# Pool engine filler instructions between the record-scatter DMAs of `pool_records`

A Trainium2 kernel in raw Bass, reviewed for correctness before it was run.

## The reference

~~~python
import numpy as np
import jax
import jax.numpy as jnp
def _softmax(x, axis=-1):
    return jax.nn.softmax(x, axis=axis)
def _gelu(x):
    return jax.nn.gelu(x, approximate=True)
def _silu(x):
    return jax.nn.silu(x)
def _sigmoid(x):
    return jax.nn.sigmoid(x)
def _layernorm(x, axis=-1, eps=1e-05):
    m = jnp.mean(x, axis=axis, keepdims=True)
    v = jnp.var(x, axis=axis, keepdims=True)
    return (x - m) / jnp.sqrt(v + eps)
def _scatter_add(tgt, idx, src, axis=0):
    return tgt.at[idx].add(src)
def _segment_sum(src, seg, n):
    return jax.ops.segment_sum(src, seg, n)
kernel_name = 'mk_gnn_resnorm_d4_gnn_r32_e615af'
def setup_inputs(seed: int=0):
    np.random.seed(seed)
    _w = jnp.asarray
    def _rec_inputs():
        import jax
        import jax.numpy as jnp
        _gk = jax.random.key(seed)
        x = -0.000202 + 1 * jax.random.normal(jax.random.fold_in(_gk, 1), (3125, 64), jnp.float32)
        _s = jax.random.randint(jax.random.fold_in(_gk, 2), (25000,), 0, 3125, jnp.int32)
        _d = jax.random.randint(jax.random.fold_in(_gk, 3), (25000,), 0, 3125, jnp.int32)
        _loop = jnp.arange(3125, dtype=jnp.int32)
        src = jnp.concatenate([_s, _d, _loop])
        dst = jnp.concatenate([_d, _s, _loop])
        _o = jnp.argsort(dst, stable=True)
        src = src[_o]
        dst = dst[_o]
        edge_attr_32 = 0.000196303 + 1.00016 * jax.random.normal(jax.random.fold_in(_gk, 12), (53125, 32), jnp.float32)
        edge_type_3 = jax.random.randint(jax.random.fold_in(_gk, 14), (53125,), 0, 3, jnp.int32)
        edge_weight = jax.random.uniform(jax.random.fold_in(_gk, 15), (53125,), jnp.float32, 0.0, 0.999998)
        return (x, src, dst, edge_attr_32, edge_type_3, edge_weight)
    x, src, dst, edge_attr_32, edge_type_3, edge_weight = _rec_inputs()
    def _L0_gnn_setup():
        import jax, jax.numpy as jnp
        import numpy as np
        N_NODES = 3125
        N_EDGES = 50000
        C = 64
        L = 3
        BN_EPS = 1e-05
        def _bn(h, g, b):
            return g * (h * (1.0 / np.sqrt(1.0 + BN_EPS))) + b
        key = jax.random.key(seed)
        ks = jax.random.split(key, 16)
        x = jax.random.normal(ks[0], (N_NODES, C), dtype=jnp.float32)
        edge_index = jax.random.randint(ks[1], (2, N_EDGES), 0, N_NODES, dtype=jnp.int32)
        s = 1.0 / np.sqrt(C)
        W1 = jax.random.normal(ks[2], (L, C, C), dtype=jnp.float32) * s
        b1 = jnp.zeros((L, C), dtype=jnp.float32)
        g1 = jnp.ones((L, C), dtype=jnp.float32)
        be1 = jnp.zeros((L, C), dtype=jnp.float32)
        W2 = jax.random.normal(ks[3], (L, C, C), dtype=jnp.float32) * s
        b2 = jnp.zeros((L, C), dtype=jnp.float32)
        g2 = jnp.ones((L, C), dtype=jnp.float32)
        be2 = jnp.zeros((L, C), dtype=jnp.float32)
        bn_g = jnp.ones((L, C), dtype=jnp.float32)
        bn_be = jnp.zeros((L, C), dtype=jnp.float32)
        eps = jnp.zeros((L,), dtype=jnp.float32)
        return {'x': x, 'edge_index': edge_index, 'eps': eps, 'W1': W1, 'b1': b1, 'g1': g1, 'be1': be1, 'W2': W2, 'b2': b2, 'g2': g2, 'be2': be2, 'bn_g': bn_g, 'bn_be': bn_be}
    _L0_gnn_all = _L0_gnn_setup()
    _L0_gnn_in = {k: v for k, v in _L0_gnn_all.items() if k in ('eps', 'W1', 'b1', 'g1', 'be1', 'W2', 'b2', 'g2', 'be2', 'bn_g', 'bn_be')}
    del _L0_gnn_all
    def _L1_gnn_setup():
        import jax, jax.numpy as jnp
        import numpy as np
        N_NODES = 50000
        N_EDGES = 25000
        F_X = 64
        F_E = 32
        H = 128
        F_OUT = 64
        def scatter_mean(vals, idx, num_segments):
            s = jax.ops.segment_sum(vals, idx, num_segments=num_segments)
            cnt = jax.ops.segment_sum(jnp.ones((vals.shape[0],), dtype=vals.dtype), idx, num_segments=num_segments)
            return s / jnp.maximum(cnt, 1.0)[:, None]
        key = jax.random.key(seed)
        ks = jax.random.split(key, 12)
        x = jax.random.normal(ks[0], (N_NODES, F_X), dtype=jnp.float32)
        edge_index = jax.random.randint(ks[1], (2, N_EDGES), 0, N_NODES)
        edge_attr = jax.random.normal(ks[2], (N_EDGES, F_E), dtype=jnp.float32)
        def lin(k, fan_in, fan_out):
            kw, kb = jax.random.split(k)
            bound = 1.0 / np.sqrt(fan_in)
            W = jax.random.uniform(kw, (fan_in, fan_out), minval=-bound, maxval=bound, dtype=jnp.float32)
            b = jax.random.uniform(kb, (fan_out,), minval=-bound, maxval=bound, dtype=jnp.float32)
            return (W, b)
        W1, b1 = lin(ks[3], F_X + F_E, H)
        W2, b2 = lin(ks[4], H, F_OUT)
        W3, b3 = lin(ks[5], F_X + F_OUT, H)
        W4, b4 = lin(ks[6], H, F_OUT)
        return {'x': x, 'edge_index': edge_index, 'edge_attr': edge_attr, 'W1': W1, 'b1': b1, 'W2': W2, 'b2': b2, 'W3': W3, 'b3': b3, 'W4': W4, 'b4': b4}
    _L1_gnn_all = _L1_gnn_setup()
    _L1_gnn_in = {k: v for k, v in _L1_gnn_all.items() if k in ('W1', 'b1', 'W2', 'b2', 'W3', 'b3', 'W4', 'b4')}
    del _L1_gnn_all
    def _L2_gnn_setup():
        import jax, jax.numpy as jnp
        import numpy as np
        N, E, D_IN, HEAD, HD = (3125, 50000, 64, 4, 16)
        REL = 64
        NEG_SLOPE = 0.01
        key = jax.random.key(seed)
        ks = jax.random.split(key, 8)
        init = lambda k, shape, fan: jax.random.normal(k, shape, jnp.float32) / np.sqrt(fan)
        return {'x': jax.random.normal(ks[0], (N, D_IN), jnp.float32), 'src': jax.random.randint(ks[1], (E,), 0, N), 'dst': jax.random.randint(ks[2], (E,), 0, N), 'Wl': init(ks[3], (D_IN, HEAD * HD), D_IN), 'bl': jnp.zeros((HEAD * HD,), jnp.float32), 'Wa': init(ks[4], (2 * HD, 1), 2 * HD), 'ba': jnp.zeros((1,), jnp.float32), 'Wd': init(ks[5], (D_IN, REL), D_IN), 'bd': jnp.zeros((REL,), jnp.float32), 'Wf': init(ks[6], (3 * REL, 1), 3 * REL), 'bf': jnp.zeros((1,), jnp.float32)}
    _L2_gnn_all = _L2_gnn_setup()
    _L2_gnn_in = {k: v for k, v in _L2_gnn_all.items() if k in ('Wl', 'bl', 'Wa', 'ba', 'Wd', 'bd', 'Wf', 'bf')}
    del _L2_gnn_all
    def _L3_gnn_setup():
        import jax, jax.numpy as jnp
        import numpy as np
        N_NODES = 50000
        N_EDGES = 25000
        D = 64
        N_REL = 3
        BN_EPS = 1e-05
        key = jax.random.key(seed)
        ks = jax.random.split(key, 6)
        h = jax.random.normal(ks[0], (N_NODES, D), dtype=jnp.float32)
        src = jax.random.randint(ks[1], (N_EDGES,), 0, N_NODES, dtype=jnp.int32)
        dst = jax.random.randint(ks[2], (N_EDGES,), 0, N_NODES, dtype=jnp.int32)
        rel_type = jax.random.randint(ks[3], (N_EDGES,), 0, N_REL, dtype=jnp.int32)
        norm = jax.random.uniform(ks[4], (N_EDGES,), dtype=jnp.float32)
        weight = jax.random.normal(ks[5], (N_REL, D, D), dtype=jnp.float32) * (2.0 / D) ** 0.5
        gamma = jnp.ones((D,), dtype=jnp.float32)
        beta = jnp.zeros((D,), dtype=jnp.float32)
        return {'h': h, 'src': src, 'dst': dst, 'rel_type': rel_type, 'norm': norm, 'weight': weight, 'gamma': gamma, 'beta': beta}
    _L3_gnn_all = _L3_gnn_setup()
    _L3_gnn_in = {k: v for k, v in _L3_gnn_all.items() if k in ('weight', 'gamma', 'beta')}
    del _L3_gnn_all
    return {'x': x, 'src': src, 'dst': dst, 'edge_attr_32': edge_attr_32, 'edge_type_3': edge_type_3, 'edge_weight': edge_weight, 'L0_gnn_eps': _L0_gnn_in['eps'], 'L0_gnn_W1': _L0_gnn_in['W1'], 'L0_gnn_b1': _L0_gnn_in['b1'], 'L0_gnn_g1': _L0_gnn_in['g1'], 'L0_gnn_be1': _L0_gnn_in['be1'], 'L0_gnn_W2': _L0_gnn_in['W2'], 'L0_gnn_b2': _L0_gnn_in['b2'], 'L0_gnn_g2': _L0_gnn_in['g2'], 'L0_gnn_be2': _L0_gnn_in['be2'], 'L0_gnn_bn_g': _L0_gnn_in['bn_g'], 'L0_gnn_bn_be': _L0_gnn_in['bn_be'], 'L1_gnn_W1': _L1_gnn_in['W1'], 'L1_gnn_b1': _L1_gnn_in['b1'], 'L1_gnn_W2': _L1_gnn_in['W2'], 'L1_gnn_b2': _L1_gnn_in['b2'], 'L1_gnn_W3': _L1_gnn_in['W3'], 'L1_gnn_b3': _L1_gnn_in['b3'], 'L1_gnn_W4': _L1_gnn_in['W4'], 'L1_gnn_b4': _L1_gnn_in['b4'], 'L2_gnn_Wl': _L2_gnn_in['Wl'], 'L2_gnn_bl': _L2_gnn_in['bl'], 'L2_gnn_Wa': _L2_gnn_in['Wa'], 'L2_gnn_ba': _L2_gnn_in['ba'], 'L2_gnn_Wd': _L2_gnn_in['Wd'], 'L2_gnn_bd': _L2_gnn_in['bd'], 'L2_gnn_Wf': _L2_gnn_in['Wf'], 'L2_gnn_bf': _L2_gnn_in['bf'], 'L3_gnn_weight': _L3_gnn_in['weight'], 'L3_gnn_gamma': _L3_gnn_in['gamma'], 'L3_gnn_beta': _L3_gnn_in['beta']}
def reference(x, src, dst, edge_attr_32, edge_type_3, edge_weight, L0_gnn_eps, L0_gnn_W1, L0_gnn_b1, L0_gnn_g1, L0_gnn_be1, L0_gnn_W2, L0_gnn_b2, L0_gnn_g2, L0_gnn_be2, L0_gnn_bn_g, L0_gnn_bn_be, L1_gnn_W1, L1_gnn_b1, L1_gnn_W2, L1_gnn_b2, L1_gnn_W3, L1_gnn_b3, L1_gnn_W4, L1_gnn_b4, L2_gnn_Wl, L2_gnn_bl, L2_gnn_Wa, L2_gnn_ba, L2_gnn_Wd, L2_gnn_bd, L2_gnn_Wf, L2_gnn_bf, L3_gnn_weight, L3_gnn_gamma, L3_gnn_beta):
    import jax
    import jax.numpy as jnp
    def _L0_gnn_ref(x, edge_index, eps, W1, b1, g1, be1, W2, b2, g2, be2, bn_g, bn_be):
        import jax, jax.numpy as jnp
        import numpy as np
        N_NODES = 3125
        N_EDGES = 50000
        C = 64
        L = 3
        BN_EPS = 1e-05
        def _bn(h, g, b):
            return g * (h * (1.0 / np.sqrt(1.0 + BN_EPS))) + b
        src, dst = (edge_index[0], edge_index[1])
        for i in range(L):
            agg = jax.ops.segment_sum(x[src], dst, num_segments=N_NODES)
            h = (1.0 + eps[i]) * x + agg
            h = jax.nn.relu(_bn(h @ W1[i] + b1[i], g1[i], be1[i]))
            h = jax.nn.relu(_bn(h @ W2[i] + b2[i], g2[i], be2[i]))
            x = _bn(h, bn_g[i], bn_be[i])
            if i < L - 1:
                x = jax.nn.relu(x)
        return x
    def _L1_gnn_ref(x, edge_index, edge_attr, W1, b1, W2, b2, W3, b3, W4, b4):
        import jax, jax.numpy as jnp
        import numpy as np
        N_NODES = 50000
        N_EDGES = 25000
        F_X = 64
        F_E = 32
        H = 128
        F_OUT = 64
        def scatter_mean(vals, idx, num_segments):
            s = jax.ops.segment_sum(vals, idx, num_segments=num_segments)
            cnt = jax.ops.segment_sum(jnp.ones((vals.shape[0],), dtype=vals.dtype), idx, num_segments=num_segments)
            return s / jnp.maximum(cnt, 1.0)[:, None]
        row, col = (edge_index[0], edge_index[1])
        h = jnp.concatenate([x[row], edge_attr], axis=1)
        h = jax.nn.relu(h @ W1 + b1)
        h = h @ W2 + b2
        agg = scatter_mean(h, col, x.shape[0])
        g = jnp.concatenate([x, agg], axis=1)
        g = jax.nn.relu(g @ W3 + b3)
        return g @ W4 + b4
    def _L2_gnn_ref(x, src, dst, Wl, bl, Wa, ba, Wd, bd, Wf, bf):
        import jax, jax.numpy as jnp
        import numpy as np
        N, E, D_IN, HEAD, HD = (3125, 50000, 64, 4, 16)
        REL = 64
        NEG_SLOPE = 0.01
        hx = x @ Wd + bd
        hs, hd_ = (hx[src], hx[dst])
        e = jnp.tanh(jnp.concatenate([hs, hd_, hs - hd_], axis=-1) @ Wf + bf)
        sign = jnp.sign(e)
        h = (x @ Wl + bl).reshape(N, HEAD, HD)
        sf = sign[:, :, None] * h[src]
        z = jnp.concatenate([sf, h[dst]], axis=-1)
        alpha = jax.nn.leaky_relu(jnp.squeeze(z @ Wa + ba, -1), NEG_SLOPE)
        amax = jax.ops.segment_max(alpha, dst, num_segments=N)
        amax = jnp.where(jnp.isfinite(amax), amax, 0.0)
        aexp = jnp.exp(alpha - amax[dst])
        denom = jax.ops.segment_sum(aexp, dst, num_segments=N)
        num = jax.ops.segment_sum(aexp[:, :, None] * sf, dst, num_segments=N)
        out = num / jnp.maximum(denom, 1e-16)[:, :, None]
        return out.reshape(N, HEAD * HD)
    def _L3_gnn_ref(h, src, dst, rel_type, norm, weight, gamma, beta):
        import jax, jax.numpy as jnp
        import numpy as np
        N_NODES = 50000
        N_EDGES = 25000
        D = 64
        N_REL = 3
        BN_EPS = 1e-05
        proj = jnp.einsum('nd,rdo->rno', h, weight)
        msg = proj[rel_type, src] * norm[:, None]
        Swh = jax.ops.segment_sum(msg, dst, num_segments=h.shape[0])
        mean = jnp.mean(h, axis=0)
        var = jnp.mean((h - mean) ** 2, axis=0)
        h_bn = (h - mean) * jax.lax.rsqrt(var + BN_EPS) * gamma + beta
        return jax.nn.relu(h_bn + Swh)
    edge_index = jnp.stack([src, dst])
    x = _layernorm(x + _L0_gnn_ref(x, edge_index, L0_gnn_eps, L0_gnn_W1, L0_gnn_b1, L0_gnn_g1, L0_gnn_be1, L0_gnn_W2, L0_gnn_b2, L0_gnn_g2, L0_gnn_be2, L0_gnn_bn_g, L0_gnn_bn_be), axis=-1)
    x = _layernorm(x + _L1_gnn_ref(x, edge_index, edge_attr_32, L1_gnn_W1, L1_gnn_b1, L1_gnn_W2, L1_gnn_b2, L1_gnn_W3, L1_gnn_b3, L1_gnn_W4, L1_gnn_b4), axis=-1)
    x = _layernorm(x + _L2_gnn_ref(x, src, dst, L2_gnn_Wl, L2_gnn_bl, L2_gnn_Wa, L2_gnn_ba, L2_gnn_Wd, L2_gnn_bd, L2_gnn_Wf, L2_gnn_bf), axis=-1)
    x = _layernorm(x + _L3_gnn_ref(x, src, dst, edge_type_3, edge_weight, L3_gnn_weight, L3_gnn_gamma, L3_gnn_beta), axis=-1)
    return x
_drawn_inputs = setup_inputs
def setup_inputs(seed=0):
    import zlib
    import numpy as np
    out = dict(_drawn_inputs(seed))
    spreads = {'L0_gnn_eps': (0.0, 0.597),
     'L0_gnn_b1': (0.0, 0.1),
     'L0_gnn_g1': (1.0, 0.2),
     'L0_gnn_be1': (0.0, 0.1),
     'L0_gnn_b2': (0.0, 0.1),
     'L0_gnn_g2': (1.0, 0.2),
     'L0_gnn_be2': (0.0, 0.1),
     'L0_gnn_bn_g': (1.0, 0.2),
     'L0_gnn_bn_be': (0.0, 0.1),
     'L2_gnn_bl': (0.0, 0.1),
     'L2_gnn_bd': (0.0, 0.1),
     'L3_gnn_gamma': (1.0, 0.2),
     'L3_gnn_beta': (0.0, 0.539)}
    factors = {'edge_attr_32': 3.594, 'L1_gnn_b1': 6.529, 'L1_gnn_b2': 3.251, 'L2_gnn_Wa': 4.845}
    for name, (base, spread) in spreads.items():
        noise = np.random.default_rng([zlib.crc32(name.encode()), seed]).standard_normal(out[name].shape)
        drawn = base * np.exp(spread * noise) if base else spread * noise
        out[name] = jnp.asarray(drawn.astype(out[name].dtype))
    for name, factor in factors.items():
        out[name] = (out[name] * factor).astype(out[name].dtype)
    return out
~~~

## The kernel before

This version passed the check below.

Parts that the change does not touch are left out, as marked.

~~~python
import math
from contextlib import ExitStack, contextmanager
import concourse.bass as bass
from concourse import mybir
from concourse.alu_op_type import AluOpType as ALU
F32 = mybir.dt.float32
I32 = mybir.dt.int32
BF16 = mybir.dt.bfloat16
F16 = mybir.dt.float16
U16 = mybir.dt.uint16
ACT = mybir.ActivationFunctionType
AX = mybir.AxisListType.X
N = 3125
C = 64
E_EDGES = 53125
FE = 32
HID = 128
HEADS, HD = 4, 16
RELS = 3
TILE = 128
WIN = 32
NP_, NT = 125, 25
BANK = 512
STEP = BANK - WIN
NB = -(-N // STEP)
HALF = 8
BODY = 2 * HALF
T_GIVEN = -(-E_EDGES // (TILE * BODY)) * BODY
BLOCKS = -(-N // WIN)
T_SORTED = -(-(T_GIVEN + BLOCKS) // BODY) * BODY
CH = 4
NCH = -(-NT // CH)
ROW2 = C + 2 * HEADS + 2
FAR = 1 << 20
BIG = 1.0e30
NEG_SLOPE = 0.01
BN_C = 1.0 / (1.0 + 1e-05) ** 0.5
N_LOADS = 20
N_CONSTS = 11
ARENA = 35200
NA = 9
NH = 8
SLOTS = 128
SB = NT + 1
BLOCK_ROWS = SLOTS * SB
REC = 4 + FE
QUARTER = T_GIVEN // 4
CHUNK = 13
RANKED = (QUARTER, T_GIVEN - QUARTER)
MAGIC = 12582912.0
PIECES = 3
YP = PIECES * C + 4
# ... lines 53 to 103 left out
def build(nc, I, out):
    def dram(name, shape, dt=F32):
        return nc.dram_tensor(name, shape, dt, kind="Internal").ap()
# ... lines 107 to 123 left out
    with ExitStack() as ctx:
        def sb(name, shape, dt=F32):
            return ctx.enter_context(nc.sbuf_tensor(name, shape, dt))
        TM = T_SORTED
# ... lines 128 to 156 left out
        stat = sb("stat", [NP_, 4, NT])
        bnst = sb("bnst", [C, 8])
        bn_sum = sb("bn_sum", [C, NCH])
        ps = ctx.enter_context(nc.psum_tensor("ps", [128, 8 * BANK], F32))
# ... lines 161 to 243 left out
        UW = C + HEADS + 1
# ... lines 245 to 264 left out
        NK = SB * HEADS
        ROW = C + HEADS
# ... lines 267 to 345 left out
        START = ("rank_in", "padded", "params", "consts", "dve", "ranked", "counted", "flag", "filed0", "filed1")
        sems = {name: ctx.enter_context(nc.semaphore(name)) for name in START}
        by_branch = []
        branch_sems = {}
        def sem(name):
            if name in sems:
                return sems[name]
            if name not in branch_sems:
                if len(branch_sems) == len(by_branch):
                    by_branch.append(ctx.enter_context(nc.semaphore(f"branch{len(by_branch)}")))
# ... lines 356 to 364 left out
        PARTS = ((0, 16), (16, NT))
# ... lines 366 to 370 left out
        V, A, M = nc.vector, nc.scalar.activation, nc.tensor.matmul
# ... lines 372 to 406 left out
        def pool_start(pool):
            g = nc.gpsimd
            g.memset(padding, 0.0).then_inc(sem("consts"), 1)
            pool.wait_ge(sem("consts"), 1)
# ... lines 411 to 648 left out
        def pool_gather(pool, E, s, table, width):
            with pool.Fori(0, E.rounds) as i:
                for h in range(2):
                    pool.wait_ge(sem(f"staged{h}"), E.staged(s, i))
                    pool.sem_inc(sem("gather_started"), 1)
                    for k in range(HALF):
                        nc.gpsimd.indirect_dma_start(
                            out=rows[:, h, k, 0:width], out_offset=None, in_=table,
                            in_offset=bass.IndirectOffsetOnAxis(ap=stage[:, h, k:k + 1], axis=0))\
# ... lines 658 to 1366 left out
        def pool_va(pool, E):
# ... lines 1368 to 1370 left out
            for c in range(E.nc):
                nc.gpsimd.indirect_dma_start(
                    out=winv[0:E.ch, c, :], out_offset=None, in_=va_tab,
                    in_offset=bass.IndirectOffsetOnAxis(ap=base_i[0:E.ch, c:c + 1], axis=0))\
# ... lines 1375 to 1510 left out
        PAIRS = [(c, j) for c in range(NCH) for j in range(0, chunk(c), 2)]
# ... lines 1512 to 1552 left out
        def act_rel(act, E):
# ... lines 1554 to 1568 left out
            act.wait_ge(sem("bn_mean"), 1)
            A(y1[0:C, 0:N], xt[:, :], ACT.Square, bias=bnst[:, 1:2], accum_out=bnst[:, 2:3])\
                .then_inc(sem("bn_square"), 1)
            act.wait_ge(sem("bn_var"), 1)
            A(bnst[:, 4:5], bnst[:, 3:4], ACT.Sqrt).then_inc(sem("bn_sd"), 1)
            with act.Fori(0, E.rounds) as i:
                for h in range(2):
                    act.wait_ge(sem(f"scattered5{h}"), i + 2)
                    stage_next(5, rel_i, i, h)
            for step in range(NCH + 2):
                if step < NCH:
                    c = step
                    act.wait_ge(sem("hbn"), c + 1)
                    A(y1[0:C, cols(c)], y1[0:C, cols(c)], ACT.Relu, bias=bnst[:, 7:8])\
                        .then_inc(sem("relu_out"), 1)
                if step >= 2:
# ... lines 1585 to 1589 left out
        def dve_rel(dve, chain, E):
            dve.wait_ge(sem("back_ev"), 3 * NCH)
            chain(V.tensor_reduce(bnst[:, 0:1], xt[:, :], AX, ALU.add))
            V.tensor_scalar(bnst[:, 1:2], bnst[:, 0:1], -1.0 / N, None, ALU.mult).then_inc(sem("bn_mean"), 1)
            dve.wait_ge(sem("bn_square"), 1)
            V.tensor_scalar(bnst[:, 3:4], bnst[:, 2:3], 1.0 / N, 1e-05, ALU.mult, ALU.add)\
                .then_inc(sem("bn_var"), 1)
            dve.wait_ge(sem("bn_sd"), 1)
            chain(V.reciprocal(bnst[:, 5:6], bnst[:, 4:5]))
            chain(V.tensor_tensor(bnst[:, 6:7], bnst[:, 5:6], prm[0:C, P_GAMMA:P_GAMMA + 1], ALU.mult))
            V.scalar_tensor_tensor(out=bnst[:, 7:8], in0=bnst[:, 1:2], scalar=bnst[:, 6:7],
                                   in1=prm[0:C, P_BETA:P_BETA + 1], op0=ALU.mult, op1=ALU.add)\
                .then_inc(sem("bn_ready"), 1)
# ... lines 1603 to 1611 left out
            for step in range(NCH + 1):
                if step < NCH:
                    c = step
                    V.scalar_tensor_tensor(out=y1[0:C, cols(c)], in0=xt[:, cols(c)], scalar=bnst[:, 6:7],
                                           in1=agg[0:C, cols(c)], op0=ALU.mult, op1=ALU.add)\
                        .then_inc(sem("hbn"), 1)
# ... lines 1618 to 1642 left out
        TG = T_GIVEN
# ... lines 1644 to 1647 left out
        RECORD = 4 + FE
# ... lines 1649 to 1659 left out
        def dve_sort(dve, chain):
# ... lines 1661 to 1664 left out
            V.memset(empty_i[:, :, 1:2], FAR).then_inc(sem("empty_ready"), 1)
            chain(V.tensor_scalar(lower, iota_f[:, :], pidx_f[:, 0:1], None, ALU.is_gt))
            chain(V.tensor_scalar(blk_i, dst_i[:, 0:TG], WIN.bit_length() - 1, None, ALU.logical_shift_right))
            chain(V.tensor_copy(blk, blk_i))
            chain(V.memset(place, 0.0))
            chain(V.memset(rest[:, 840:850], 0.0))
            with chain.loop(BLOCKS, 13) as i:
                chain(V.tensor_scalar(member, blk, at_blk, None, ALU.is_equal))
                chain(V.tensor_tensor_scan(rank, member, member, 0.0, ALU.add, ALU.bypass))
                V.tensor_copy(held, rank[:, TG - 1:TG]).then_inc(sem("held"), 1)
                dve.wait_ge(sem("held_sums"), i + 1)
                chain(V.tensor_scalar(before, bank(0, 1), first, -1.0, ALU.add, ALU.add))
                chain(V.tensor_scalar(full, bank(0, 1, 1), float(TILE - 1), None, ALU.add))
                chain(V.tensor_scalar(rank, rank, before, None, ALU.add))
                chain(V.tensor_tensor(rank, rank, member, ALU.mult))
                chain(V.tensor_tensor(place, place, rank, ALU.add))
                chain(V.tensor_copy(full_i, full))
                chain(V.tensor_scalar(full_i, full_i, 7, None, ALU.logical_shift_right))
                chain(V.tensor_scalar(full_i, full_i, 7, None, ALU.logical_shift_left))
                chain(V.tensor_copy(full, full_i))
                chain(V.tensor_tensor(first, first, full, ALU.add))
                chain(V.tensor_scalar(at_blk, at_blk, 1.0, None, ALU.add))
            chain(V.tensor_scalar(spare, pidx_f[:, 0:1], float(T_SORTED * TILE), None, ALU.add))
            chain(V.tensor_scalar(member, blk, float(FAR // WIN), spare, ALU.is_equal, ALU.mult))
            chain(V.tensor_tensor(place, place, member, ALU.add))
            V.tensor_copy(place_i, place).then_inc(sem("places"), 1)
            E = ordered
            for c in range(E.nc):
                dve.wait_ge(sem("dst_tr"), c + 1)
                V.tensor_copy(dst_tm[0:E.ch, c, :], bank(3 + c % 2, TILE)[0:E.ch, :])\
                    .then_inc(sem("dst_tr_ev"), 1)
            dve.wait_ge(sem("dst_tr_ev"), E.nc)
            dve_min_max(dve, chain, E)
        def pe_sort(pe):
            pe.wait_ge(sem("fb_consts"), 3)
            pe.wait_ge(sem("empty_ready"), 1)
            with pe.Fori(0, BLOCKS) as i:
                pe.wait_ge(sem("held"), i + 1)
                M(bank(0, 1), lower, held, start=True, stop=True, skip_group_check=True)
                M(bank(0, 1, 1), ones[:, :], held, start=True, stop=True, skip_group_check=True)\
                    .then_inc(sem("held_sums"), 1)
            with pe.Fori(0, T_SORTED // HALF) as i:
                pe.wait_ge(sem("rec_back"), i * 16 + 16)
                for k in range(HALF):
                    ins = nc.tensor.transpose(bank(1 + k // 4, TILE, (k % 4) * TILE)[0:FE, :],
                                              rec[:, k, 4:RECORD], ident[:, :])
                ins.then_inc(sem("attr_tr"), 1)
            for c in range(ordered.nc):
                pe.wait_ge(sem("dst_back"), 1)
                if c >= 2:
                    pe.wait_ge(sem("dst_tr_ev"), c - 1)
                nc.tensor.transpose(bank(3 + c % 2, TILE)[0:ordered.ch, :],
                                    dst_f[:, c * ordered.ch:(c + 1) * ordered.ch], ident[:, :])\
                    .then_inc(sem("dst_tr"), 1)
        def act_sort(act):
            act.wait_ge(sem("consts"), N_CONSTS)
            act.wait_ge(sem("fb_consts"), 3)
            act.wait_ge(sem("edges_in"), 64)
            act.wait_ge(sem("places"), 1)
            act.sem_inc(sem("rec_free"), 1)
            with act.Fori(0, T_GIVEN // HALF) as i:
                act.wait_ge(sem("rec_free"), i + 1)
                eight = bass.ds(i * HALF, HALF)
                A(place_st, place_i[:, eight], ACT.Copy).then_inc(sem("rec_cols"), 1)
                for f, of in enumerate((src_i, dst_i, rel_i)):
                    A(rec_i[:, :, f], of[:, eight], ACT.Copy).then_inc(sem("rec_cols"), 1)
                A(rec[:, :, 3], wgt[:, eight], ACT.Copy).then_inc(sem("rec_cols"), 1)
            with act.Fori(0, T_SORTED // HALF) as i:
                act.wait_ge(sem("rec_back"), i * 16 + 16)
                eight = bass.ds(i * HALF, HALF)
                for f, to in enumerate((src_i, dst_i, rel_i)):
                    A(to[:, eight], rec_i[:, :, f], ACT.Copy)
                A(dst_f[:, eight], rec_i[:, :, 1], ACT.Copy)
                A(wgt[:, eight], rec[:, :, 3], ACT.Copy)
                act.wait_ge(sem("attr_tr"), i + 1)
                act.wait_ge(sem("attr_stored"), i * 16 + 16)
                A(attr_s, ps[0:FE, BANK:3 * BANK], ACT.Copy).then_inc(sem("attr_back"), 1)
            act.wait_ge(sem("attr_back"), T_SORTED // HALF + 1)
            act.wait_ge(sem("attr_stored"), 16 * (T_SORTED // HALF + 1))
            act.sem_inc(sem("dst_back"), 1)
        def sp_sort(sp):
            sp.wait_ge(sem("counted"), 4)
            sp.wait_ge(sem("padded"), 16 * NT + 16)
            for k in range(2):
                sp.wait_ge(sem(f"filed{k}"), 16 * CHUNK * len(range(k, QUARTER // CHUNK, 2)))
            sp.sem_inc(sem("fb_start"), 1)
            for to, of in ((src_i[:, 0:T_GIVEN], "src_e"), (dst_i[:, 0:T_GIVEN], "dst_e"),
                           (rel_i[:, 0:T_GIVEN], "rel_e"), (wgt[:, 0:T_GIVEN], "wgt_e")):
                sp.dma_start(to, I[of]).then_inc(sem("edges_in"), 16)
            sp.wait_ge(sem("empty_ready"), 1)
            with sp.Fori(0, T_SORTED // HALF + 1) as i:
                sp.dma_start(records[bass.ds(i * (HALF * TILE), HALF * TILE), :]
                             .rearrange("(k p) f -> p k f", p=TILE), empty).then_inc(sem("emptied"), 16)
            with sp.Fori(0, T_GIVEN // HALF) as i:
                sp.wait_ge(sem("rec_free"), i + 1)
                sp.dma_start(rec[:, :, 4:RECORD], I["attr_r"][bass.ds(i * (HALF * TILE), HALF * TILE), :]
                             .rearrange("(k p) f -> p k f", p=TILE)).then_inc(sem("rec_attr"), 16)
            sp.wait_ge(sem("rec_free"), T_GIVEN // HALF + 1)
            sp.sem_inc(sem("attr_back"), 1)
            sp.sem_inc(sem("attr_stored"), 16)
            with sp.Fori(0, T_SORTED // HALF) as i:
                at = sp.snap(i * (HALF * TILE), min_val=0, max_val=(T_SORTED - HALF) * TILE)
                sp.wait_ge(sem("attr_back"), i + 1)
                sp.dma_start(rec, records[bass.ds(at, HALF * TILE), :]
                             .rearrange("(k p) f -> p k f", p=TILE)).then_inc(sem("rec_back"), 16)
                sp.wait_ge(sem("attr_back"), i + 2)
                sp.sem_inc(sem("gather_started"), 1)
                sp.dma_start(attr_sorted[:, bass.ds(at, HALF * TILE)], attr_s)\
                    .then_inc(sem("attr_stored"), 16)
            sp.wait_ge(sem("attr_stored"), 16 * (T_SORTED // HALF + 1))
        def pool_sort(pool):
            g = nc.gpsimd
            pool.wait_ge(sem("fb_start"), 1)
            g.memset(src_i[:, T_GIVEN:TM + BODY], 0).then_inc(sem("fb_consts"), 1)
            g.memset(rel_i[:, T_GIVEN:TM + BODY], 0).then_inc(sem("fb_consts"), 1)
            g.memset(rows[:, :, :, C:C + 1], 1.0).then_inc(sem("fb_consts"), 1)
            pool.wait_ge(sem("emptied"), 16 * (T_SORTED // HALF + 1))
            with pool.Fori(0, T_GIVEN // HALF) as i:
                pool.wait_ge(sem("rec_attr"), i * 16 + 16)
                pool.wait_ge(sem("rec_cols"), i * 5 + 5)
                pool.sem_inc(sem("gather_started"), 1)
                for k in range(HALF):
                    nc.gpsimd.indirect_dma_start(
                        out=records, out_offset=bass.IndirectOffsetOnAxis(ap=place_st[:, k:k + 1], axis=0),
                        in_=rec[:, k, :], in_offset=None).then_inc(sem("scattered_rec"), 16)
                pool.wait_ge(sem("scattered_rec"), i * (16 * HALF) + 16 * HALF)
                pool.sem_inc(sem("rec_free"), 1)
        def fits(eng):
            eng.wait_ge(sem("flag"), 1)
            return eng.value_load(flag[0:1, 0:1], min_val=0, max_val=1)
        def sp_passes(sp, E):
            sp_gin(sp, E)
            sp_edge(sp, E)
            sp_att_tables(sp, E)
            sp_signs(sp, E)
            sp_va(sp, E)
            sp_soft(sp, E)
            sp_rel(sp, E)
            sp_out(sp)
        def pool_passes(pool, E):
            pool_gin(pool, E)
            pool_edge(pool, E)
            pool_att_tables(pool, E)
            pool_gather(pool, E, 4, att_tab, ROW2)
            pool_va(pool, E)
            pool_rel(pool, E)
        def act_passes(act, E):
            act_gin(act, E)
            act_edge(act, E)
            act_att_tables(act, E)
            act_signs(act, Chain(act, sem("act")), E)
            act_va(act, E)
            act_soft(act, E)
            act_rel(act, E)
        def dve_passes(dve, chain, E):
            dve_edges(dve, chain, E)
            dve_gin(dve, chain, E)
            dve_edge(dve, chain, E)
            dve_att_tables(dve, chain, E)
            dve_signs(dve, chain, E)
            dve_va(dve, chain, E)
            dve_soft(dve, chain, E)
            dve_rel(dve, chain, E)
        def pe_passes(pe, E):
            pe_edges(pe, E)
            pe_gin(pe, E)
            pe_edge(pe, E)
            pe_att_tables(pe, E)
            pe_signs(pe, E)
            pe_va(pe, E)
            pe_soft(pe, E)
            pe_rel(pe, E)
        def last_tile(d):
            return min((83 * d + 103) // 5, T_GIVEN - 1)
        def last_chunk(d):
            return last_tile(d) // CHUNK
        def groups(d):
            return [range(4 * g, min(4 * g + 4, SB)) for g in range(7)]
        def sb_tiles(g):
            return range(4 * g, min(4 * g + 4, NT))
        def pool_records(pool, part):
            if part == 0:
                pool.wait_ge(sem("ranked"), 3)
                pool.wait_ge(sem("padded"), 16 * NT + 16)
            else:
                pool.wait_ge(sem("places_made"), 1)
            for c in (range(QUARTER // CHUNK), range(QUARTER // CHUNK, T_GIVEN // CHUNK))[part]:
                if part:
                    pool.wait_ge(sem(f"rec_in{((c + 1) * CHUNK - 1) // QUARTER}"), 16)
                if c >= 2:
                    pool.wait_ge(sem(f"filed{c % 2}"), 16 * CHUNK * (c // 2))
                for t in range(c * CHUNK, (c + 1) * CHUNK):
                    nc.gpsimd.indirect_dma_start(
                        out=recs, out_offset=bass.IndirectOffsetOnAxis(ap=slot_row[:, t:t + 1], axis=0),
                        in_=rec_in[:, t, :], in_offset=None).then_inc(sem(f"filed{c % 2}"), 16)
        OPEN = 4
        READY = 5 * CH
        LAST_E1 = 40
        DEGREES = 36
        STEPS = 26 * 2 + NT + 6
        LN1_AT = 26 * 2 + NT - 1 - 12 + 5
        PX_AT = 26 * 2 + NT
        def at_step(l, p):
            return p + 1 if l == 0 else 26 * l + max(p, OPEN - 1)
        def block_at_place(l, p):
            return NT - 1 - p if l == 2 else p
        def placed(l, g):
            return [p for p in range(NT) if at_step(l, p) == g]
        def tail_at(l, g, part):
            for i in range(NCH):
                c = NCH - 1 - i if l == 2 else i
                p = NT - 1 - tiles(c)[0] if l == 2 else tiles(c)[-1]
                if at_step(l, p) + (1 if l == 0 else 2) + part == g:
                    return i, c
            return None, None
        def sp_shadow(sp):
            for q in range(1, 4):
                if q == 2:
                    sp.wait_ge(sem("places_made"), 1)
                sp_quarter(sp, q)
            sp.wait_ge(sem("weights_made"), 7)
            for to, of in ((w3_rows[C:C + 1, :], b23[:, :]), (watt[C + 1:C + 2, :], batt[:, :]),
                           (xt_rows[C + 1:C + 2, :], ones[0:NT, 0:NP_]), (w1a_rows[C + 1:C + 2, :], I["b1_row"])):
                sp.dma_start(to, of).then_inc(sem("rows_in"), 16)
            ahead = 0
            for step in range(NT + 1):
                if step < NT:
                    d = step
                    for c in range(max(0, last_chunk(d) - 1), last_chunk(d) + 1):
                        sp.wait_ge(sem(f"filed{c % 2}"), 16 * CHUNK * (c // 2 + 1))
                    if d >= 2:
                        sp.wait_ge(sem("ids_made"), d - 1)
                        sp.wait_ge(sem("attr_packed"), d - 1)
                    sp.dma_start(recd[d % 2], block_rows(d)).then_inc(sem(f"block_in{d % 2}"), 16)
                    filed = (last_chunk(d) + 1) * CHUNK * REC
                    while ahead < NA and ahead + 2 <= d and (ahead + 1) * NT * SLOTS // 2 <= filed:
                        sp.wait_ge(sem(f"adj_stored{ahead % 2}"), 16 * ((d - 2 - ahead % 2) // 2 + 1))
                        sp_adjacency(sp, ahead)
                        ahead += 1
                if step >= 1:
                    d = step - 1
                    sp.wait_ge(sem("adj_made"), 7 * d + 7)
                    sp.dma_start(adj_out[d], adj[d % 2].rearrange("p s n -> p (s n)"))\
                        .then_inc(sem(f"adj_stored{d % 2}"), 16)
                    sp.wait_ge(sem("hot"), 7 * d + 7)
                    sp.dma_start(hot_out[d], hot_d[d % 2].rearrange("p j n -> p (j n)"))\
                        .then_inc(sem(f"hot_stored{d % 2}"), 16)
                    sp.wait_ge(sem("ids_turned"), d + 1)
                    sp.dma_start(ids_out[d].rearrange("k (j e) -> (k j) e", e=SLOTS), idrow[d % 2])\
                        .then_inc(sem(f"ids_stored{d % 2}"), 16)
                    if d < NT - 1:
                        sp_e1(sp, d)
                if step >= 2:
                    sp_segments(sp, step - 2)
            sp_segments(sp, NT - 1)
            for half in range(2):
                sp.wait_ge(sem(f"adj_stored{half}"), 16 * (NT // 2 + 1 - half))
            for b in range(ahead, NT):
                if b >= NA:
                    sp.wait_ge(sem("z_mm"), NT + b - NA + 1)
                sp_adjacency(sp, b)
            sp_e1(sp, NT - 1)
            sp_degrees(sp)
            for b in reversed(range(NT - NA)):
                sp.wait_ge(sem("z_mm"), 2 * NT + (NT - 1 - b) - NA + 1)
                sp_adjacency(sp, b)
        def sp_segments(sp, d):
            sp.wait_ge(sem("seg_made"), d + 1)
            for k in range(HEADS):
                sp.dma_start(seg_out[d, k * SB:(k + 1) * SB, :], seg[d % 2]).then_inc(sem(f"seg_stored{d % 2}"), 16)
        def sp_adjacency(sp, b):
            sp.dma_start(adj_in[b % NA].rearrange("p s n -> p (s n)"), adj_out[b]).then_inc(sem(f"adj_back{b % NA}"), 16)
        def adj_landed(l, b):
            if l == 1:
                return 16 * (b // NA + 1)
            top = max(e for e in range(NT) if e % NA == b % NA)
            return 16 * (top // NA + 1 + (top - b) // NA)
        def sp_e1(sp, d):
            for half, (a, b) in enumerate(((0, 16), (16, SB))):
                sp.wait_ge(sem("e1_made"), 8 * d + ((4, 8) if d < NT - 1 else (4, 7))[half])
                sp.dma_start(e1_out[d][:, a * HID:b * HID], e1_buf[:, a * HID:b * HID])\
                    .then_inc(sem(f"e1_stored{half}"), 16)
        def dve_shadow(dve, chain):
            chain(V.tensor_scalar(block_at, iota_f[:, 0:NT], float(NP_), None, ALU.mult))
            chain(V.tensor_scalar(eps1[:, :], prm[:, P_EPS:P_EPS + 3], 1.0, None, ALU.add))
            for k in range(2):
                chain(V.memset(yp[k][:, :, PIECES * C:YP], 1.0))
            for c in range(NCH):
                dve_left(dve, -1, c, c)
                dve_low(dve, -1, c, c)
            for step in range(STEPS):
                if step < NT:
                    d = step
                    dve.wait_ge(sem(f"block_in{d % 2}"), 16 * (d // 2 + 1))
                    if d >= 2:
                        dve.wait_ge(sem("turned"), d - 1)
                    got = recd[d % 2].rearrange("p (j f) -> p j f", f=REC)
                    got_i = recd[d % 2].bitcast(I32).rearrange("p (j f) -> p j f", f=REC)
                    ids = idt[d % 2]
                    at = -float(NP_ * d)
                    V.tensor_tensor(ids[:, 1, 0:NT], got_i[:, 0:NT, 0], block_at, ALU.subtract)
                    V.tensor_scalar(ids[:, 1, NT:SB], got_i[:, NT:SB, 0], at, None, ALU.add)
                    chain(V.tensor_scalar(ids[:, 0, :], got_i[:, :, 1], at, 511.0, ALU.add, ALU.min))
                    chain(V.tensor_scalar(ids[:, 1, :], ids[:, 1, :], 511.0, None, ALU.min))
                    V.scalar_tensor_tensor(out=ids[:, 2, :], in0=got_i[:, :, 2], scalar=128.0, in1=ids[:, 1, :],
                                           op0=ALU.mult, op1=ALU.add)
                    V.tensor_copy(w_all[:, d, :], got[:, :, 3]).then_inc(sem("ids_made"), 1)
                    if d >= 2:
                        dve.wait_ge(sem("adj_mm"), 7 * (d - 1))
                        dve.wait_ge(sem(f"hot_stored{d % 2}"), 16 * (d // 2))
                    dve_hot(d, [NT])
                    for g in range(7):
                        dve_hot(d, sb_tiles(g)).then_inc(sem("hot"), 1)
                if 1 <= step <= NT:
                    d = step - 1
                    dve.wait_ge(sem("ids_turned"), d + 1)
                    if d >= 2:
                        dve.wait_ge(sem(f"seg_stored{d % 2}"), 64 * (d // 2))
                    ends = idrow[d % 2][0:SB, :]
                    V.tensor_tensor(seg[d % 2][:, 128:255], ends[:, 1:128], ends[:, 0:127], ALU.not_equal)
                    chain(V.tensor_tensor(seg[d % 2][:, 255:256], ends[:, 0:1], ends[:, 127:128], ALU.not_equal))
                    V.tensor_scalar(seg[d % 2][:, 0:1], seg[d % 2][:, 255:256], -BIG, None, ALU.mult)
                    V.tensor_scalar(seg[d % 2][:, 1:128], seg[d % 2][:, 128:255], -BIG, None, ALU.mult)\
                        .then_inc(sem("seg_made"), 1)
                if 2 <= step <= NT + 1:
                    dve_z(dve, chain, 0, step - 2)
                for l in range(3):
                    dve_tail(dve, chain, l, step)
                for l in (1, 2):
                    for p in placed(l, step - 1):
                        dve_z(dve, chain, l, p)
                if step == DEGREES:
                    dve_degrees(dve, chain)
                if 0 <= step - LN1_AT < 3:
                    ln1_head(chain, 0, step - LN1_AT)
                if step == LN1_AT + 4:
                    ln1_end(dve, chain, 0)
                if step == PX_AT + 1:
                    dve_px_left(dve, 0)
                if step == PX_AT + 3:
                    for k in range(3):
                        ln1_head(chain, 1, k)
        def dve_hot(d, js):
            for j in js:
                V.tensor_scalar(hot_s[d % 2][:, j, :], iota16[:, :], idt[d % 2][:, 1, j:j + 1], None, ALU.is_equal)
            for j in js:
                ins = V.tensor_scalar(hot_d[d % 2][:, j, :], iota16[:, :], idt[d % 2][:, 0, j:j + 1], None,
                                      ALU.is_equal)
            return ins
        def pe_shadow(pe):
            for c in range(NCH):
                pe_y(pe, -1, c, c)
            for step in range(STEPS):
                if step < NT:
                    d = step
                    pe.wait_ge(sem("ids_made"), d + 1)
                    pe.wait_ge(sem("attr_packed"), d + 1)
                    if d >= 1:
                        pe.wait_ge(sem("attr_turned"), d)
                        pe.wait_ge(sem("e1_made"), 8 * d)
                    nc.tensor.transpose(bank(0, SLOTS)[0:3 * SB, :], idt[d % 2].rearrange("p k j -> p (k j)"),
                                        ident[:, :])
                    for g, js in enumerate(groups(d)):
                        m = FE * len(js)
                        to = bank(0, SLOTS, 128 * (g + 1)) if g < 3 else bank(1, SLOTS, 128 * (g - 3))
                        ins = nc.tensor.transpose(to[0:m, :], attc[:, g * 128:g * 128 + m], ident[:, :])
                    ins.then_inc(sem("turned"), 1)
                    for g in range(7):
                        n = 7 * d + g
                        pe.wait_ge(sem("hot"), n + 1)
                        if n >= 2:
                            pe.wait_ge(sem("adj_made"), n - 1)
                        for k, j in enumerate(sb_tiles(g)):
                            to = bank(4 + n % 2, SLOTS, k * SLOTS)
                            ins = M(to, hot_s[d % 2][:, j, :], hot_d[d % 2][:, j, :], start=True, stop=j != d,
                                    skip_group_check=True)
                            if j == d:
                                ins = M(to, hot_s[d % 2][:, NT, :], hot_d[d % 2][:, NT, :], start=False, stop=True,
                                        skip_group_check=True)
                        if g == 6:
                            for j in range(SB):
                                ins = M(bank(4 + n % 2, 1, 256 + j), hot_d[d % 2][:, j, :], one16[:, 0:1], start=True,
                                        stop=True, skip_group_check=True)
                        ins.then_inc(sem("adj_mm"), 1)
                if step < NT - 1:
                    pe.wait_ge(sem("attr_turned"), step + 1)
                    pe_e1_half(pe, step, 0)
                if 1 <= step <= NT:
                    d = step - 1
                    pe.wait_ge(sem("adj_made"), 7 * d + 7)
                    pe.wait_ge(sem("z_read"), d)
# ... lines 2056 to 2334 left out
        LAG = 3
# ... lines 2336 to 2398 left out
        OUT, EVICT, ROOT, SCALED, TURN, TURNED, HUP, HIGH, LEFT, MID, LOW = 3, 4, 9, 11, 13, 15, 17, 19, 21, 23, 25
        E_STEPS = 7 * (NT + 1) + LAG + 2 + LOW + 1
# ... lines 2401 to 2528 left out
        def pool_edge2(pool):
            for s in range(G7):
# ... lines 2531 to 2534 left out
                if s >= NH:
                    pool.wait_ge(sem("act_summed"), s - NH + 1)
                nc.gpsimd.tensor_copy(hot_e[s % NH][:, 0:len(js), :], hot_in[d % 2][:, js[0]:js[0] + len(js), :])\
                    .then_inc(sem("dst_hot"), 1)
        def act_watt(act):
# ... lines 2540 to 2656 left out
        HS, HD_, HN = 2, 4, 3
# ... lines 2658 to 3057 left out
        def act_rel2(act):
# ... lines 3059 to 3074 left out
            act.wait_ge(sem("bn_mean"), 1)
            A(y1[0:C, 0:N], xt[:, :], ACT.Square, bias=bnst[:, 1:2], accum_out=bnst[:, 2:3])\
                .then_inc(sem("bn_square"), 1)
            act.wait_ge(sem("bn_var"), 1)
            A(bnst[:, 4:5], bnst[:, 3:4], ACT.Sqrt).then_inc(sem("bn_sd"), 1)
            act_norm(act, 3, LN4)
        def pool_rel2(pool):
            for q in range(G4):
# ... lines 3083 to 3086 left out
                x = xrel[q % 3].rearrange("p t j f -> p t (j f)")
                nc.gpsimd.tensor_tensor(x[:, 1, 0:m], x[:, 0, 0:m], hi(x[:, 0, :])[:, 0:m], ALU.subtract)\
                    .then_inc(sem("r_left"), 1)
                pool.wait_ge(sem("r_left"), q + 1)
                nc.gpsimd.tensor_tensor(x[:, 2, 0:m], x[:, 1, 0:m], hi(x[:, 1, :])[:, 0:m], ALU.subtract)\
                    .then_inc(sem("r_low"), 1)
        def dve_rel2(dve, chain):
# ... lines 3094 to 3100 left out
            for n in range(len(PAIRS)):
# ... lines 3102 to 3115 left out
                if n == len(PAIRS) - 2:
                    dve.wait_ge(sem("back_ev"), 3 * NCH)
                    chain(V.tensor_reduce(bnst[:, 0:1], bn_sum[:, :], AX, ALU.add))
                    V.tensor_scalar(bnst[:, 1:2], bnst[:, 0:1], -1.0 / N, None, ALU.mult).then_inc(sem("bn_mean"), 1)
            def bn_step(step):
                if step == 1:
                    dve.wait_ge(sem("bn_square"), 1)
                    V.tensor_scalar(bnst[:, 3:4], bnst[:, 2:3], 1.0 / N, 1e-05, ALU.mult, ALU.add)\
                        .then_inc(sem("bn_var"), 1)
                elif step == 2:
                    dve.wait_ge(sem("bn_sd"), 1)
                    chain(V.reciprocal(bnst[:, 5:6], bnst[:, 4:5]))
                    chain(V.tensor_tensor(bnst[:, 6:7], bnst[:, 5:6], prm[0:C, P_GAMMA:P_GAMMA + 1], ALU.mult))
                    chain(V.scalar_tensor_tensor(out=bnst[:, 7:8], in0=bnst[:, 1:2], scalar=bnst[:, 6:7],
                                                 in1=prm[0:C, P_BETA:P_BETA + 1], op0=ALU.mult, op1=ALU.add))
                    for k in range(2):
                        ins = V.tensor_scalar(tabn[0:C, 1, k * C:(k + 1) * C], ident[0:C, 0:C], bnst[:, 6 + k:7 + k],
                                              None, ALU.mult)
                    ins.then_inc(sem("bn_diag"), 1)
# ... lines 3135 to 3209 left out
        def _(sp):
# ... lines 3211 to 3213 left out
            with sp.Else(), branch(sorted_sems):
                sp_sort(sp)
                sp_passes(sp, ordered)
        @block.gpsimd
        def _(pool):
            pool_start(pool)
# ... lines 3220 to 3300 left out
def kernel(**inputs):
# ... lines 3302 to 3306 left out
    args = {k[3:]: nc.dram_tensor(k, v.shape, mybir.dt.from_np(v.dtype), kind="ExternalInput").ap()
            for k, v in arrays.items()}
    out = nc.dram_tensor("out", [N, C], F32, kind="ExternalOutput").ap()
# ... lines 3310 to 3313 left out
~~~

## The change

`pool_records` files the edge records into the per-block table with one indirect DMA per tile, in chunks of 13. This version puts a small Pool instruction, a memset of the `bnst` statistics tile to zero, between consecutive scatters of a chunk, which changes how they are spaced on the Pool queue. `bnst` serves as the target because it is small and its real values are computed only in the last layer, where every column is written before it is read.

~~~diff
--- before.py
+++ after.py
@@ -1856,8 +1856,10 @@
                 for t in range(c * CHUNK, (c + 1) * CHUNK):
                     nc.gpsimd.indirect_dma_start(
                         out=recs, out_offset=bass.IndirectOffsetOnAxis(ap=slot_row[:, t:t + 1], axis=0),
                         in_=rec_in[:, t, :], in_offset=None).then_inc(sem(f"filed{c % 2}"), 16)
+                    if t < (c + 1) * CHUNK - 1:
+                        nc.gpsimd.memset(bnst[:, :], 0.0)
         OPEN = 4
         READY = 5 * CH
         LAST_E1 = 40
         DEGREES = 36
~~~

## The check

The check is the build for the chip, then a run in the instruction-level simulator with its race detector on. The run must end, and the outputs must be finite and agree with the reference within bounds. The ways it can end:

A. it passes
B. a data race: two accesses to the same memory (SBUF, PSUM or DRAM) that nothing orders, a PSUM bank conflict among them
C. a semaphore race: a wait that different increments can meet, or an increment or clear that is not ordered with a wait and can change what the wait sees
D. deadlock or hang: instructions wait on each other for ever, whether the build finds the cycle, the simulator stops, or the run times out
E. NaN or inf turns up in an output or on the way
F. wrong values: finite, but they differ from the reference by more than the check allows
G. a read of memory that was never written or still holds another tile's data, or an access out of bounds
H. the build refuses the kernel: no space, an operand or instruction that the hardware rules do not allow, or a check of the builder such as low-precision accumulation
I. the chip stops the program with an error

## The review, before the run

**Trip counts.** `T_GIVEN` is ceil(53125/2048)·16 = 416, so `QUARTER` is 104. Part 0 covers 8 chunks and part 1 covers 24. The condition `t < (c + 1) * CHUNK - 1` gives 12 memsets per chunk, 384 in all. Each memset stands between two scatters, and the last scatter of every chunk follows its last memset.

**Semaphores.** The memset carries no `then_inc`, and no wait is added or moved. `filed0` and `filed1` still receive 16 per scatter, 208 per chunk. So `16 * CHUNK * (c // 2)` in `pool_records` and `16 * CHUNK * (c // 2 + 1)` in `sp_shadow` count as before. The fallback's wait in `sp_sort` is also unchanged. No new wait can starve, and no increment can be mistaken for another.

**The scatters.** They read `slot_row[:, t:t + 1]` and `rec_in[:, t, :]` and write `recs`. The memset touches none of these. `bnst` is an allocation of its own, `sb("bnst", [C, 8])`, not a view into an arena that early phases use.

**`bnst` against its later users.** The visible users are `act_rel`, `dve_rel`, `act_rel2` and `dve_rel2`.
- The first write in the main path is `V.tensor_reduce(bnst[:, 0:1], bn_sum[:, :], AX, ALU.add)`, behind `dve.wait_ge(sem("back_ev"), 3 * NCH)`.
- That point needs the attention layer. The layer needs the edge layer, whose Pool work is `pool_edge2` with `then_inc(sem("dst_hot"), 1)`, a later Pool compute instruction.
- The memsets have no increment of their own, so this relies on a later instruction's completion covering earlier ones on the same engine.
- The passing version already relies on that for VectorE. `V.tensor_tensor(ids[:, 1, 0:NT], ...)` has no increment, and only the later `chain(...)` covers it before `ids[:, 1, :]` is read back.
- In the fallback, part 0 comes before `fb_start`, and the statistics run after the sort and three layers.

**Values.** Column 0 is the reduce, 1 the negative mean, 2 the Square's `accum_out`, 3 the variance, 4 the Sqrt, 5 the reciprocal, and 6 and 7 the affine terms. Each is written before it is read. Zeros left from the early phase reach no output, so wrong values or NaN could only come from a memset landing late.

**Least trusted place: memset against memset.** Consecutive memsets write the same 64×8 words on the same engine with no semaphore wait between them. The indirect DMA in between is not a fence. The GPSIMD reference in the Trainium skill says consecutive Pool instructions are no barrier between the eight cores.
- The hazard described there is a read of partitions that a different core wrote. Here core k writes its own 16 partitions both times, in its own order, with the same value. Physically this is harmless.
- The open question is whether the detector reports a write-after-write inside one engine. The kernel guards same-engine read-after-write everywhere, for example `pool.wait_ge(sem("r_left"), q + 1)` in `pool_rel2`.
- It does issue two matmuls to one PSUM region with no wait between them, `start=True` then `start=False`, in `pe_shadow`. So ordered writes from one in-order engine are accepted at least there.
- No visible line repeats an unguarded Pool write, so this suspicion is only partly closed.

**Build rules.** A Pool memset of fp32 SBUF is already used, for example on `rows[:, :, :, C:C + 1]`. The tile has 64 partitions starting at its base. There is no PSUM operand and no dtype question. The extra 384 small instructions add time but no blocking.

**Deadlock.** The Pool queue stays in order. The memset waits for nothing, and any contention for the shared SBUF port ends with the VectorE instruction.

Chances: A 0.58, B 0.33, C 0.01, D 0.02, E 0.01, F 0.02, G 0.01, H 0.01, I 0.01.

Forecast: A

## The result

The version failed with a data race.

~~~text
RaceCondition: Single-core race (core 0)
WRITE(bnst) without proper synchronization with prior op WRITE(bnst) which is Pool instruction #18, but this WRITE is only synchronized with Pool instructions through #16.
Prior Instruction I-1556 :  PL Memset out=[dt.float32@bnst_set:[[8, 64], [1, 8]]] mode=Const constant=0 
Current Instruction I-1560 :  PL Memset out=[dt.float32@bnst_set:[[8, 64], [1, 8]]] mode=Const constant=0 
~~~

## The repair

A later version passed the same check. Against the failing version:

~~~diff
--- before.py
+++ after.py
@@ -1851,20 +1851,22 @@
             for c in (range(QUARTER // CHUNK), range(QUARTER // CHUNK, T_GIVEN // CHUNK))[part]:
                 if part:
                     pool.wait_ge(sem(f"rec_in{((c + 1) * CHUNK - 1) // QUARTER}"), 16)
                 if c >= 2:
                     pool.wait_ge(sem(f"filed{c % 2}"), 16 * CHUNK * (c // 2))
                 for t in range(c * CHUNK, (c + 1) * CHUNK):
                     nc.gpsimd.indirect_dma_start(
                         out=recs, out_offset=bass.IndirectOffsetOnAxis(ap=slot_row[:, t:t + 1], axis=0),
                         in_=rec_in[:, t, :], in_offset=None).then_inc(sem(f"filed{c % 2}"), 16)
-                    if t < (c + 1) * CHUNK - 1:
-                        nc.gpsimd.memset(bnst[:, :], 0.0)
+                    if part and t % CHUNK < CHUNK - 1:
+                        if t > QUARTER:
+                            pool.wait_ge(sem("spaced"), t - t // CHUNK - (QUARTER - QUARTER // CHUNK))
+                        nc.gpsimd.memset(bnst[:, :], 0.0).then_inc(sem("spaced"), 1)
         OPEN = 4
         READY = 5 * CH
         LAST_E1 = 40
         DEGREES = 36
         STEPS = 26 * 2 + NT + 6
         LN1_AT = 26 * 2 + NT - 1 - 12 + 5
         PX_AT = 26 * 2 + NT
         def at_step(l, p):
             return p + 1 if l == 0 else 26 * l + max(p, OPEN - 1)
~~~

## Why

**The fault.** The change puts `nc.gpsimd.memset(bnst[:, :], 0.0)` after each scatter of a chunk except the last. Every one of these memsets writes the whole of `bnst`, 64 partitions by 8 fp32 words. None carries a `then_inc`, so no wait can name its completion directly.

Within a chunk the Pool queue reads: scatter, memset, scatter, memset, and so on. Between two memsets stands only an `indirect_dma_start`. Its `filed` semaphore counts scatters that have landed, and nothing waits for it between two scatters of one chunk.

The waits that do exist stand at the head of a chunk, or before the loop on `ranked`, `padded` and `places_made`. They can cover earlier work, but not a memset issued after them. So the second of two neighbouring memsets overwrites bytes whose previous writer is not known to have finished.

**The message.** Both instructions in the message are `PL Memset` with `out=[dt.float32@bnst_set:[[8, 64], [1, 8]]]` and `constant=0`. These are the added writes, and the clash is write against write on one engine. The prior memset is Pool instruction #18. The current one is "only synchronized with Pool instructions through #16", so the latest Pool work known to be complete ends before the prior memset. The detector does not take issue order on the Pool queue as completion. Which tile's memset was #18 cannot be counted out, because Pool instructions issued earlier are left out above.

**The repair.** Two lines give part 1 its order. `.then_inc(sem("spaced"), 1)` makes each memset's completion visible. `pool.wait_ge(sem("spaced"), t - t // CHUNK - (QUARTER - QUARTER // CHUNK))` makes each memset wait for all earlier ones. With `QUARTER` 104 and `CHUNK` 13 the value is t − t//13 − 96:

- t = 104 is the first memset, and `if t > QUARTER` skips its wait.
- t = 105 waits for 1, the one memset issued so far.
- t = 115 waits for 11, the memsets of tiles 104 to 114.
- t = 117, the first tile of the next chunk, waits for 12, because tile 116 has no memset.
- t = 414 is the last memset and waits for 287 of 288.

Each value is exactly the number of earlier memsets. The order therefore holds across chunk boundaries, and no wait asks for more than has been issued.

The word `part` in `if part and ...` does something else. It drops the 96 memsets of part 0, which had the same fault, so there the race goes because the writes go. Why part 0 was dropped is not shown. `spaced` is not in `START`, so `sem` would take it from the semaphores handed out per branch. That fits part 0 running before the branches, but the call is among the lines left out. The test `t % CHUNK < CHUNK - 1` selects the same tiles as the old test and plays no part.

In part 1 the repair adds real order; it does not hide the access from the detector. It changes no stored byte, since every memset writes zero.

**Not settled.** The number #18 points to part 0, whose 96 memsets come before any of part 1, but how the checker numbers Pool instructions is not shown. The evidence also does not show whether the increments and waits in part 0 as well would pass (not run). In the repaired version no other engine is shown waiting on `spaced`, and that version passes. So the ordering of the part 1 memsets against the later uses of `bnst` was sufficient.

## On a chip

Probably only the checker objects. The GPSIMD reference in the Trainium skill says that core k serves partitions 16k to 16k+15 of every instruction and starts the next one when its own share is done; the hazard measured there is a read of partitions that a different core wrote. Here both memsets give each partition to the same core and write the same zero, so by the code and that page no byte can come out different; no chip run is shown.

## The review in hindsight

The review found the exact place, "Least trusted place: memset against memset", and saw that the DMA between them "is not a fence". It gave B 0.33 and still chose A.

The step that went wrong is the weight put on "So ordered writes from one in-order engine are accepted at least there." The sentence rests on two matmuls in `pe_shadow`, the second with `start=False`. They form one accumulation group in PSUM on the tensor engine. That they pass says nothing of two plain SBUF writes on Pool, and the carry-over was not checked.

The review had the opposing evidence in hand. `g.memset(padding, 0.0).then_inc(sem("consts"), 1)` is followed at once by `pool.wait_ge(sem("consts"), 1)`. In `pool_rel2`, Pool waits on its own `r_left` before reading its own result. The second shows that the kernel does not trust Pool program order between a write and a read of it; what the first wait guards is left out. The review itself noted that "No visible line repeats an unguarded Pool write", which should have counted towards a race.

The argument that the write is "Physically" harmless was sound, but it answers a question about the chip, while the check asks for order. The semaphore counts and the values agree with the code as printed. Nothing shown contradicts the judgement on the later uses of `bnst`, though the only run shown to pass with memsets in place is the repaired one, with memsets in part 1 alone.

## What to carry to other kernels

When Pool filler or spacing instructions are added, treat their dummy destination as a real buffer: a second write to it needs a wait that covers the first, or an explicit drain, even on the same engine and with the same value. An indirect DMA between two Pool instructions does not order them for the race detector. Give each filler an increment, and check that each wait equals the number of fillers already issued, across chunk boundaries too.
